# Raw-Bass kernel for gated cross-attention followed by a top-2 MoE: four-slot pipelined attention phase, batched routing, and a two-tile expert loop

A Trainium2 kernel in raw Bass, reviewed for correctness before it was run.

## The reference

~~~python
import numpy as np
import jax
import jax.numpy as jnp
def _softmax(x, axis=-1):
    return jax.nn.softmax(x, axis=axis)
def _gelu(x):
    return jax.nn.gelu(x, approximate=True)
def _silu(x):
    return jax.nn.silu(x)
def _sigmoid(x):
    return jax.nn.sigmoid(x)
def _layernorm(x, axis=-1, eps=1e-05):
    m = jnp.mean(x, axis=axis, keepdims=True)
    v = jnp.var(x, axis=axis, keepdims=True)
    return (x - m) / jnp.sqrt(v + eps)
def _scatter_add(tgt, idx, src, axis=0):
    return tgt.at[idx].add(src)
def _segment_sum(src, seg, n):
    return jax.ops.segment_sum(src, seg, n)
kernel_name = 'mk_flamingo_gated_d1_seqx_r8_fd40aa'
def setup_inputs(seed: int=0):
    np.random.seed(seed)
    _w = jnp.asarray
    def _rec_inputs():
        import jax
        import jax.numpy as jnp
        _rk = jax.random.key(seed)
        x = -0.0002928 + 1 * jax.random.normal(jax.random.fold_in(_rk, 1), (32, 128, 128), jnp.float32)
        _lenS = 128 - jax.random.randint(jax.random.fold_in(_rk, 7), (32,), 0, max(1, 128 // 4) + 1, jnp.int32)
        _lenS2 = 128 - jax.random.randint(jax.random.fold_in(_rk, 8), (32,), 0, max(1, 128 // 4) + 1, jnp.int32)
        _ctx_1024P = jax.random.normal(jax.random.fold_in(_rk, 11), (32, 16, 128), jnp.float32)
        _ctx_1024c = jax.random.dirichlet(jax.random.fold_in(_rk, 511), 0.3 * jnp.ones((16,), jnp.float32), (32, 128))
        _ctx_1024t = jnp.einsum('bsk,bkd->bsd', _ctx_1024c, _ctx_1024P)
        _ctx_1024t = _ctx_1024t * jax.lax.rsqrt(jnp.mean(jnp.square(_ctx_1024t)) + 1e-12) * 0.953939
        ctx_1024 = -1.39393e-06 + 0.999914 * (_ctx_1024t + 0.3 * jax.random.normal(jax.random.fold_in(_rk, 611), (32, 128, 128), jnp.float32))
        _g = jax.random.normal(jax.random.fold_in(_rk, 9001), (2, 1), jnp.float32)
        _g = jnp.sign(_g) * jnp.maximum(jnp.abs(_g), 1.0) + (_g == 0) * 1.0
        g_xattn = _g[0]
        g_ffn = _g[1]
        return (x, ctx_1024, g_xattn, g_ffn)
    x, ctx_1024, g_xattn, g_ffn = _rec_inputs()
    def _L0_xattn_setup():
        import jax, jax.numpy as jnp
        import numpy as np
        D_MODEL = 64
        N_HEADS = 8
        D_KEYS = D_MODEL // N_HEADS
        DIN = D_MODEL * 2
        DPROJ = D_KEYS * N_HEADS * 2
        B, L = (2, 256)
        key = jax.random.key(seed)
        ks = jax.random.split(key, 11)
        s_in = 1.0 / np.sqrt(DIN)
        s_out = 1.0 / np.sqrt(DPROJ)
        return {'queries': jax.random.normal(ks[0], (B, L, DIN), jnp.float32), 'keys': jax.random.normal(ks[1], (B, L, DIN), jnp.float32), 'values': jax.random.normal(ks[2], (B, L, DIN), jnp.float32), 'Wq': jax.random.normal(ks[3], (DPROJ, DIN), jnp.float32) * s_in, 'bq': jax.random.normal(ks[4], (DPROJ,), jnp.float32) * s_in, 'Wk': jax.random.normal(ks[5], (DPROJ, DIN), jnp.float32) * s_in, 'bk': jax.random.normal(ks[6], (DPROJ,), jnp.float32) * s_in, 'Wv': jax.random.normal(ks[7], (DPROJ, DIN), jnp.float32) * s_in, 'bv': jax.random.normal(ks[8], (DPROJ,), jnp.float32) * s_in, 'Wo': jax.random.normal(ks[9], (DIN, DPROJ), jnp.float32) * s_out, 'bo': jax.random.normal(ks[10], (DIN,), jnp.float32) * s_out}
    _L0_xattn_all = _L0_xattn_setup()
    _L0_xattn_in = {k: v for k, v in _L0_xattn_all.items() if k in ('Wq', 'bq', 'Wk', 'bk', 'Wv', 'bv', 'Wo', 'bo')}
    del _L0_xattn_all
    def _L0_ffn_setup():
        import jax, jax.numpy as jnp
        import numpy as np
        LN_EPS = 1e-05
        def _swiglu(h, w_gate_up, w_down):
            gu = h @ w_gate_up.T
            gate, up = jnp.split(gu, 2, axis=-1)
            return jax.nn.silu(gate) * up @ w_down.T
        key = jax.random.key(seed)
        ks = jax.random.split(key, 6)
        d_model, d_ff, E = (128, 512, 8)
        shared_d_ff = d_ff // 4
        routed_d_ff = d_ff - shared_d_ff
        B, S = (4, 256)
        x = jax.random.normal(ks[0], (B, S, d_model), dtype=jnp.float32)
        ln_gamma = jnp.ones((d_model,), jnp.float32)
        ln_beta = jnp.zeros((d_model,), jnp.float32)
        router_w = jax.random.normal(ks[1], (E, d_model), jnp.float32) * 0.02
        gate_up_w = jax.random.normal(ks[2], (E, 2 * routed_d_ff, d_model), jnp.float32) * (1.0 / np.sqrt(d_model))
        down_w = jax.random.normal(ks[3], (E, d_model, routed_d_ff), jnp.float32) * (1.0 / np.sqrt(routed_d_ff))
        shared_gate_up_w = jax.random.normal(ks[4], (2 * shared_d_ff, d_model), jnp.float32) * (1.0 / np.sqrt(d_model))
        shared_down_w = jax.random.normal(ks[5], (d_model, shared_d_ff), jnp.float32) * (1.0 / np.sqrt(shared_d_ff))
        return dict(x=x, ln_gamma=ln_gamma, ln_beta=ln_beta, router_w=router_w, gate_up_w=gate_up_w, down_w=down_w, shared_gate_up_w=shared_gate_up_w, shared_down_w=shared_down_w)
    _L0_ffn_all = _L0_ffn_setup()
    _L0_ffn_in = {k: v for k, v in _L0_ffn_all.items() if k in ('ln_gamma', 'ln_beta', 'router_w', 'gate_up_w', 'down_w', 'shared_gate_up_w', 'shared_down_w')}
    del _L0_ffn_all
    return {'x': x, 'ctx_1024': ctx_1024, 'g_xattn': g_xattn, 'g_ffn': g_ffn, 'L0_xattn_Wq': _L0_xattn_in['Wq'], 'L0_xattn_bq': _L0_xattn_in['bq'], 'L0_xattn_Wk': _L0_xattn_in['Wk'], 'L0_xattn_bk': _L0_xattn_in['bk'], 'L0_xattn_Wv': _L0_xattn_in['Wv'], 'L0_xattn_bv': _L0_xattn_in['bv'], 'L0_xattn_Wo': _L0_xattn_in['Wo'], 'L0_xattn_bo': _L0_xattn_in['bo'], 'L0_ffn_ln_gamma': _L0_ffn_in['ln_gamma'], 'L0_ffn_ln_beta': _L0_ffn_in['ln_beta'], 'L0_ffn_router_w': _L0_ffn_in['router_w'], 'L0_ffn_gate_up_w': _L0_ffn_in['gate_up_w'], 'L0_ffn_down_w': _L0_ffn_in['down_w'], 'L0_ffn_shared_gate_up_w': _L0_ffn_in['shared_gate_up_w'], 'L0_ffn_shared_down_w': _L0_ffn_in['shared_down_w']}
def reference(x, ctx_1024, g_xattn, g_ffn, L0_xattn_Wq, L0_xattn_bq, L0_xattn_Wk, L0_xattn_bk, L0_xattn_Wv, L0_xattn_bv, L0_xattn_Wo, L0_xattn_bo, L0_ffn_ln_gamma, L0_ffn_ln_beta, L0_ffn_router_w, L0_ffn_gate_up_w, L0_ffn_down_w, L0_ffn_shared_gate_up_w, L0_ffn_shared_down_w):
    import jax
    import jax.numpy as jnp
    def _L0_xattn_ref(queries, keys, values, Wq, bq, Wk, bk, Wv, bv, Wo, bo):
        import jax, jax.numpy as jnp
        import numpy as np
        D_MODEL = 64
        N_HEADS = 8
        D_KEYS = D_MODEL // N_HEADS
        DIN = D_MODEL * 2
        DPROJ = D_KEYS * N_HEADS * 2
        B, L = (2, 256)
        b, l, _ = queries.shape
        H, E = (N_HEADS, 2)
        q = (queries @ Wq.T + bq).reshape(b, l, -1, H, E)
        k = (keys @ Wk.T + bk).reshape(b, l, -1, H, E)
        v = (values @ Wv.T + bv).reshape(b, l, -1, H, E)
        scale = 1.0 / np.sqrt(E)
        scores = jnp.einsum('bnlhe,bnshe->bnhls', q, k)
        A = jax.nn.softmax(scale * scores, axis=-1)
        out = jnp.einsum('bnhls,bnshd->bnlhd', A, v)
        out = out.reshape(b, l, -1)
        return out @ Wo.T + bo
    def _L0_ffn_ref(x, ln_gamma, ln_beta, router_w, gate_up_w, down_w, shared_gate_up_w, shared_down_w):
        import jax, jax.numpy as jnp
        import numpy as np
        LN_EPS = 1e-05
        def _swiglu(h, w_gate_up, w_down):
            gu = h @ w_gate_up.T
            gate, up = jnp.split(gu, 2, axis=-1)
            return jax.nn.silu(gate) * up @ w_down.T
        B, S, D = x.shape
        E = router_w.shape[0]
        top_k = 2
        xt = x.reshape(-1, D)
        mu = jnp.mean(xt, axis=-1, keepdims=True)
        var = jnp.mean(jnp.square(xt - mu), axis=-1, keepdims=True)
        normed = (xt - mu) * jax.lax.rsqrt(var + LN_EPS) * ln_gamma + ln_beta
        logits = normed.astype(jnp.float32) @ router_w.T
        probs = jax.nn.softmax(logits, axis=-1)
        top_v, top_i = jax.lax.top_k(probs, top_k)
        gates = jax.nn.softmax(top_v, axis=-1)
        comb = jnp.sum(jax.nn.one_hot(top_i, E, dtype=gates.dtype) * gates[..., None], axis=1)
        out = jnp.zeros_like(normed)
        for e in range(E):
            y = _swiglu(normed, gate_up_w[e], down_w[e])
            out = out + comb[:, e, None] * y
        out = out + _swiglu(normed, shared_gate_up_w, shared_down_w)
        return out.reshape(B, S, D)
    x = x + jnp.tanh(g_xattn[0]) * _L0_xattn_ref(_layernorm(x, axis=-1), ctx_1024, ctx_1024, L0_xattn_Wq, L0_xattn_bq, L0_xattn_Wk, L0_xattn_bk, L0_xattn_Wv, L0_xattn_bv, L0_xattn_Wo, L0_xattn_bo)
    x = x + jnp.tanh(g_ffn[0]) * _L0_ffn_ref(_layernorm(x, axis=-1), L0_ffn_ln_gamma, L0_ffn_ln_beta, L0_ffn_router_w, L0_ffn_gate_up_w, L0_ffn_down_w, L0_ffn_shared_gate_up_w, L0_ffn_shared_down_w)
    return x
_drawn_inputs = setup_inputs
def setup_inputs(seed=0):
    import zlib
    import numpy as np
    out = dict(_drawn_inputs(seed))
    spreads = {'L0_ffn_ln_gamma': (1.0, 0.2), 'L0_ffn_ln_beta': (0.0, 0.1)}
    factors = {}
    for name, (base, spread) in spreads.items():
        noise = np.random.default_rng([zlib.crc32(name.encode()), seed]).standard_normal(out[name].shape)
        drawn = base * np.exp(spread * noise) if base else spread * noise
        out[name] = jnp.asarray(drawn.astype(out[name].dtype))
    for name, factor in factors.items():
        out[name] = (out[name] * factor).astype(out[name].dtype)
    return out
~~~

## The kernel

A first version; none has passed the check yet.

The kernel runs the whole gated layer on one core with hand-placed semaphores. A software pipeline over 32 tiles, four slots deep, does layernorm, QKV, the per-position 8x8 attention, the output projection, the second norm and the router logits, and spills x1, the transposed normed tile and the logits to DRAM. Routing is then computed for all tokens at once on the vector engine. A last loop handles two tiles per trip through eight experts and a shared expert, accumulating each tile in one PSUM bank.

~~~python
import numpy as np
import concourse.bass as bass
from concourse import mybir
from contextlib import ExitStack
FP32 = mybir.dt.float32
BF16 = mybir.dt.bfloat16
ALU = mybir.AluOpType
ACT = mybir.ActivationFunctionType
AX = mybir.AxisListType
B = 32
L = 128
D = 128
N, H, E2 = 8, 8, 2
NH = N * H
PAIRS = N * H * N
EPS = 1e-5
SM_SCALE = 1.0 / np.sqrt(E2)
EXPERTS = 8
F = 384
FS = 128
FC = F // 128
SLOTS = 4
FIRST, LAST = 3, 27
def attention_then_moe(nc, t):
    ctx = ExitStack()
    with ctx:
        def sb(name, shape, dt=FP32):
            return ctx.enter_context(nc.sbuf_tensor(name, shape, dt))
        def ps(name, shape, dt=FP32):
            return ctx.enter_context(nc.psum_tensor(name, shape, dt))
        def sem(name):
            return ctx.enter_context(nc.semaphore(name))
        def sems(name):
            return [sem(f"{name}{i}") for i in range(SLOTS)]
        x1_dram = nc.dram_tensor("x1_dram", [B, L, D], FP32).ap()
        nT_dram = nc.dram_tensor("nT_dram", [B, D, L], FP32).ap()
        lg_dram = nc.dram_tensor("lg_dram", [B, L, EXPERTS], FP32).ap()
        wq, wkv, wo = sb("wq_sb", [D, D]), sb("wkv_sb", [D, 2 * D]), sb("wo_sb", [D, D])
        bqkv_all = sb("bqkv_all", [L, 3 * D])
        bo_all = sb("bo_all", [L, D])
        gamma, beta = sb("gamma_sb", [D, 1]), sb("beta_sb", [D, 1])
        router = sb("router_sb", [D, EXPERTS])
        w_gu = sb("w_gu", [D, EXPERTS, 2 * F])
        w_dn = sb("w_dn", [128, EXPERTS * FC, D])
        ws_gu = sb("ws_gu", [D, 2 * FS])
        ws_dn = sb("ws_dn", [FS, D])
        gates_in = sb("gates_in", [L, 2])
        gates = sb("gates", [L, 2])
        ident = sb("ident", [128, 128])
        minus_half = sb("minus_half", [L, 1])
        def slots(name, shape):
            return [sb(f"{name}{i}", shape) for i in range(SLOTS)]
        xin, cin, xres = slots("xin", [L, D]), slots("cin", [L, D]), slots("xres", [L, D])
        stats, mv = slots("stats", [L, 6]), slots("mv", [L, 2])
        vareps, rstd, xn = slots("vareps", [L, 1]), slots("rstd", [L, 1]), slots("xn", [L, D])
        hcT = slots("hcT", [D, 2 * L])
        qkv = slots("qkv", [L, 3 * D])
        prod = slots("prod", [L, E2, PAIRS])
        smax = slots("smax", [L, NH])
        probs = slots("probs", [L, PAIRS])
        weighted = slots("weighted", [L, N, D])
        den, rden = slots("den", [L, NH]), slots("rden", [L, NH])
        attn, attnT = slots("attn", [L, D]), slots("attnT", [D, L])
        x1 = slots("x1_", [L, D])
        stats2, mv2 = slots("stats2_", [L, 6]), slots("mv2_", [L, 2])
        vareps2, rstd2, xhat = slots("vareps2_", [L, 1]), slots("rstd2_", [L, 1]), slots("xhat", [L, D])
        nT, lg = slots("nT", [D, L]), slots("lg", [L, EXPERTS])
        lg_all = sb("lg_all", [L, B, EXPERTS])
        comb = sb("comb", [L, B, EXPERTS])
        rt = [sb(f"rt{i}", [L, B, EXPERTS]) for i in range(4)]
        rs = [sb(f"rs{i}", [L, B]) for i in range(4)]
        iota_e = sb("iota_e", [L, EXPERTS])
        nTe = [sb(f"nTe{i}", [D, L]) for i in range(2)]
        x1e = [sb(f"x1e{i}", [L, D]) for i in range(2)]
        silu = [sb(f"silu{i}", [L, F]) for i in range(2)]
        hid = [sb(f"hid{i}", [L, F]) for i in range(2)]
        hidT = [sb(f"hidT{i}", [128, F]) for i in range(2)]
        out_sb = [sb(f"out_sb{i}", [L, D]) for i in range(2)]
        banks = [ps(f"bank{i}", [128, 512]) for i in range(4)]
        pairs = [ps(f"pair{i}", [128, 2, 512]) for i in range(2)]
        score_ps = banks[0:2]
        qkv_ps, xcT_ps = banks[2], banks[3]
        sum_ps, attnT_ps = pairs[0][:, 0, :], pairs[0][:, 1, :]
        oproj_ps, tail_ps = pairs[1][:, 0, :], pairs[1][:, 1, :]
        weights_in = sem("weights_in")
        bcast_in = sem("bcast_in")
        const_made = sem("const_made")
        ident_made = sem("ident_made")
        gates_done = sem("gates_done")
        bo_done = sem("bo_done")
        xc_in = sems("xc_in")
        xres_in = sems("xres_in")
        x1_out, nT_out, lg_out = sems("x1_out"), sems("nT_out"), sems("lg_out")
        stat_step = sem("stat_step")
        norm_step = sem("norm_step")
        xcT_ready = sem("xcT_ready")
        hcT_done = sem("hcT_done")
        qkv_ready = sem("qkv_ready")
        qkv_done = sem("qkv_done")
        prod0_done = sem("prod0_done")
        prod1_done = sem("prod1_done")
        scores_ready = sem("scores_ready")
        max_done = sem("max_done")
        shifted = sem("shifted")
        exp_done = sem("exp_done")
        den_done = sem("den_done")
        rden_done = sem("rden_done")
        weighted0_done = sem("weighted0_done")
        weighted1_done = sem("weighted1_done")
        sum_ready = sem("sum_ready")
        attn_done = sem("attn_done")
        attnT_ready = sem("attnT_ready")
        attnT_done = sem("attnT_done")
        oproj_ready = sem("oproj_ready")
        xres_done = sem("xres_done")
        x1_done = sem("x1_done")
        stat2_step = sem("stat2_step")
        norm2_step = sem("norm2_step")
        xhatT_ready = sem("xhatT_ready")
        nT_done = sem("nT_done")
        logits_ready = sem("logits_ready")
        lg_done = sem("lg_done")
        lg_in = sem("lg_in")
        route_step = sem("route_step")
        route_exp = sem("route_exp")
        comb_done = sem("comb_done")
        tile_in = [sem(f"tile_in{i}") for i in range(2)]
        gu_ready = sem("gu_ready")
        silu_done = sem("silu_done")
        hid_done = sem("hid_done")
        hidT_ready = sem("hidT_ready")
        hidT_done = sem("hidT_done")
        acc_ready = sem("acc_ready")
        out_done = sem("out_done")
        out_stored = [sem(f"out_stored{i}") for i in range(2)]
        block = ctx.enter_context(nc.Block())
        W_LOADS = 10
        class It:
            def __init__(self, i, r):
                self.i, self.r = i, r
            def of(self, off):
                return It(self.i, self.r + off)
            @property
            def slot(self):
                return self.r % SLOTS
            @property
            def b(self):
                return self.i * SLOTS + self.r
            def times(self, k, add=0):
                return self.i * (SLOTS * k) + (self.r * k + add)
            def round(self, k):
                return self.i * k + (self.r // SLOTS + 1) * k
            @property
            def inside(self):
                return not isinstance(self.i, int) or 0 <= self.b < B
        def scores_of(s, e):
            q = qkv[s][:, 0:D].rearrange("p (l h e) -> p l h e", l=N, h=H)[:, :, :, e]
            k = qkv[s][:, D:2 * D].rearrange("p (s h e) -> p h s e", s=N, h=H)[:, :, :, e]
            return (prod[s][:, e, :].rearrange("p (l h s) -> p l h s", l=N, h=H),
                    q.unsqueeze(3).broadcast_to([L, N, H, N]), k.unsqueeze(1).broadcast_to([L, N, H, N]))
        def weighted_of(s, e):
            p = probs[s][:, :].rearrange("p (l h s) -> p s l h", l=N, h=H)
            v = qkv[s][:, 2 * D:3 * D].rearrange("p (s h e) -> p s h e", s=N, h=H)[:, :, :, e]
            return (weighted[s][:, :, :].rearrange("p s (l h e) -> p s l h e", l=N, h=H)[:, :, :, :, e],
                    p, v.unsqueeze(2).broadcast_to([L, N, N, H]))
        spare = {}
        def own_wait(eng, semaphore, value):
            if not isinstance(value, int):
                if eng.engine not in spare:
                    spare[eng.engine] = eng.alloc_register(f"spare{len(spare)}")
                eng.reg_mov(spare[eng.engine], value)
                eng.wait_ge(ident_made, 1)
                value = spare[eng.engine]
            eng.wait_ge(semaphore, value)
        def every_iteration(eng, body):
            for b in range(-4, FIRST):
                body(It(0, b))
            with eng.Fori(0, (LAST - FIRST) // SLOTS) as i:
                for r in range(FIRST, FIRST + SLOTS):
                    body(It(i, r))
            for b in range(LAST, B + 2):
                body(It(0, b))
        @block.sync
        def _(sp):
            for dst, src in ((wq, t["wq"]), (wkv, t["wkv"]), (wo, t["wo"]),
                             (gamma, t["gamma"]), (beta, t["beta"]), (router, t["router"]),
                             (ws_gu, t["ws_gu"]), (ws_dn, t["ws_dn"])):
                sp.dma_start(dst[:, :], src).then_inc(weights_in, 16)
            sp.dma_start(w_gu[:, :, :], t["w_gu"]).then_inc(weights_in, 16)
            sp.dma_start(w_dn[:, :, :], t["w_dn"]).then_inc(weights_in, 16)
            def body(it):
                ld = it.of(4)
                if ld.inside:
                    if it.inside:
                        sp.wait_ge(norm_step, it.times(3, 3))
                        sp.wait_ge(xcT_ready, it.times(1, 1))
                    sp.dma_start(xin[ld.slot][:, :], t["x"][ld.b]).then_inc(xc_in[ld.slot], 16)
                    sp.dma_start(cin[ld.slot][:, :], t["ctx"][ld.b]).then_inc(xc_in[ld.slot], 16)
                if it.inside:
                    sp.dma_start(xres[it.slot][:, :], t["x"][it.b]).then_inc(xres_in[it.slot], 16)
                ta = it.of(-1)
                if ta.inside:
                    sp.wait_ge(x1_done, ta.times(1, 1))
                    sp.dma_start(x1_dram[ta.b], x1[ta.slot][:, :]).then_inc(x1_out[ta.slot], 16)
                ta = it.of(-2)
                if ta.inside:
                    sp.wait_ge(nT_done, ta.times(1, 1))
                    sp.dma_start(nT_dram[ta.b], nT[ta.slot][:, :]).then_inc(nT_out[ta.slot], 16)
                    sp.wait_ge(lg_done, ta.times(1, 1))
                    sp.dma_start(lg_dram[ta.b], lg[ta.slot][:, :]).then_inc(lg_out[ta.slot], 16)
            every_iteration(sp, body)
            for s in range(SLOTS):
                for done in (x1_out, nT_out, lg_out):
                    sp.wait_ge(done[s], 16 * (B // SLOTS))
            sp.dma_start(lg_all[:, :, :], lg_dram.rearrange("b l e -> l b e")).then_inc(lg_in, 16)
            def load_tile(i, k, first):
                if not first:
                    sp.wait_ge(out_done, 2 * i + k - 1)
                sp.dma_start(nTe[k][:, :], nT_dram[2 * i + k]).then_inc(tile_in[k], 16)
                sp.dma_start(x1e[k][:, :], x1_dram[2 * i + k]).then_inc(tile_in[k], 16)
            def store_tile(i, k):
                sp.wait_ge(out_done, 2 * i + k + 1)
                sp.dma_start(t["out"][2 * i + k], out_sb[k][:, :]).then_inc(out_stored[k], 16)
            load_tile(0, 0, True)
            load_tile(0, 1, True)
            with sp.Fori(1, B // 2) as i:
                for k in range(2):
                    load_tile(i, k, False)
                    store_tile(i - 1, k)
            store_tile(B // 2 - 1, 0)
            store_tile(B // 2 - 1, 1)
            for k in range(2):
                sp.wait_ge(out_stored[k], 16 * (B // 2))
        @block.gpsimd
        def _(pool):
            pool.memset(ident[:, :], 0.0).then_inc(const_made, 1)
            pool.memset(minus_half[:, :], -0.5).then_inc(const_made, 1)
            pool.wait_ge(const_made, 2)
            pool.affine_select(out=ident[:, :], in_=ident[:, :], compare_op=ALU.not_equal, fill=1.0, base=0,
                               pattern=[[-1, 128]], channel_multiplier=1).then_inc(ident_made, 1)
            for dst, src in ((bqkv_all[:, :], t["bqkv"]), (bo_all[:, :], t["bo"])):
                pool.dma_start(dst, src.broadcast_to([L, src.shape[-1]])).then_inc(bcast_in, 16)
            for k in range(2):
                pool.dma_start(gates_in[:, k:k + 1], t["g"][:, k:k + 1].broadcast_to([L, 1])).then_inc(bcast_in, 16)
            pool.wait_ge(bcast_in, 64)
            pool.wait_ge(gates_done, 1)
            pool.tensor_scalar(bo_all[:, :], bo_all[:, :], gates[:, 0:1], None, ALU.mult).then_inc(bo_done, 1)
            pool.wait_ge(bo_done, 1)
            def body(it):
                if it.of(1).inside:
                    s, n = it.of(1).slot, it.of(1)
                    pool.wait_ge(qkv_done, n.times(1, 1))
                    pool.tensor_tensor(*scores_of(s, 1), ALU.mult).then_inc(prod1_done, 1)
                if it.of(3).inside:
                    s, n = it.of(3).slot, it.of(3)
                    own_wait(pool, stat_step, n.times(2, 2))
                    pool.tensor_scalar(vareps[s][:, :], mv[s][:, 1:2], EPS, None, ALU.add).then_inc(norm_step, 1)
                    pool.wait_ge(norm_step, n.times(3, 1))
                    pool.tensor_tensor(rstd[s][:, :], vareps[s][:, :], minus_half[:, :], ALU.pow).then_inc(norm_step, 1)
                    own_wait(pool, norm_step, n.times(3, 2))
                    pool.tensor_scalar(xn[s][:, :], xin[s][:, :], mv[s][:, 0:1], rstd[s][:, 0:1],
                                       ALU.subtract, ALU.mult).then_inc(norm_step, 1)
                if it.inside:
                    s = it.slot
                    pool.wait_ge(exp_done, it.times(1, 1))
                    pool.tensor_tensor(*weighted_of(s, 1), ALU.mult).then_inc(weighted1_done, 1)
                    pool.wait_ge(xres_in[s], it.round(16))
                    pool.tensor_tensor(xres[s][:, :], xres[s][:, :], bo_all[:, :], ALU.add).then_inc(xres_done, 1)
                if it.of(-1).inside:
                    s, n = it.of(-1).slot, it.of(-1)
                    own_wait(pool, stat2_step, n.times(2, 2))
                    pool.tensor_scalar(vareps2[s][:, :], mv2[s][:, 1:2], 1.0 + EPS, EPS * EPS, ALU.mult, ALU.add)\
                        .then_inc(norm2_step, 1)
                    pool.wait_ge(norm2_step, n.times(3, 1))
                    pool.tensor_tensor(rstd2[s][:, :], vareps2[s][:, :], minus_half[:, :], ALU.pow).then_inc(norm2_step, 1)
                    own_wait(pool, norm2_step, n.times(3, 2))
                    pool.tensor_scalar(xhat[s][:, :], x1[s][:, :], mv2[s][:, 0:1], rstd2[s][:, 0:1],
                                       ALU.subtract, ALU.mult).then_inc(norm2_step, 1)
            every_iteration(pool, body)
        @block.tensor
        def _(pe):
            pe.wait_ge(weights_in, W_LOADS * 16)
            pe.wait_ge(ident_made, 1)
            def body(it):
                if it.of(-1).inside:
                    n = it.of(-1)
                    pe.wait_ge(attn_done, n.times(1, 1))
                    if n.of(-1).inside:
                        pe.wait_ge(attnT_done, n.times(1))
                    pe.transpose(attnT_ps[:, 0:128], attn[n.slot][:, :], ident[:, :]).then_inc(attnT_ready, 1)
                if it.of(-2).inside:
                    n = it.of(-2)
                    pe.wait_ge(norm2_step, n.times(3, 3))
                    if n.of(-1).inside:
                        pe.wait_ge(lg_done, n.times(1))
                    pe.transpose(tail_ps[:, 0:128], xhat[n.slot][:, :], ident[:, :]).then_inc(xhatT_ready, 1)
                if it.of(2).inside:
                    n = it.of(2)
                    pe.wait_ge(xc_in[n.slot], n.round(32))
                    pe.wait_ge(norm_step, n.times(3, 3))
                    if n.of(-1).inside:
                        pe.wait_ge(hcT_done, n.times(1))
                    pe.transpose(xcT_ps[:, 0:128], xn[n.slot][:, :], ident[:, :])
                    pe.transpose(xcT_ps[:, 128:256], cin[n.slot][:, :], ident[:, :]).then_inc(xcT_ready, 1)
                if it.of(1).inside:
                    n = it.of(1)
                    pe.wait_ge(prod0_done, n.times(1, 1))
                    pe.wait_ge(prod1_done, n.times(1, 1))
                    if n.of(-2).inside:
                        pe.wait_ge(shifted, n.times(1, -1))
                    pe.matmul(score_ps[n.r % 2][:, :], ident[:, :], prod[n.slot][:, 0, :], start=True, stop=False)
                    pe.matmul(score_ps[n.r % 2][:, :], ident[:, :], prod[n.slot][:, 1, :], start=False, stop=True)\
                        .then_inc(scores_ready, 1)
                if it.of(-1).inside:
                    n = it.of(-1)
                    pe.wait_ge(attnT_done, n.times(1, 1))
                    if n.of(-1).inside:
                        pe.wait_ge(x1_done, n.times(1))
                    pe.matmul(oproj_ps[:, 0:D], attnT[n.slot][:, :], wo[:, :], start=True, stop=True).then_inc(oproj_ready, 1)
                if it.of(-2).inside:
                    n = it.of(-2)
                    pe.wait_ge(nT_done, n.times(1, 1))
                    pe.matmul(tail_ps[:, 0:EXPERTS], nT[n.slot][:, :], router[:, :], start=True, stop=True)\
                        .then_inc(logits_ready, 1)
                if it.of(2).inside:
                    n = it.of(2)
                    pe.wait_ge(hcT_done, n.times(1, 1))
                    if n.of(-1).inside:
                        pe.wait_ge(qkv_done, n.times(1))
                    pe.matmul(qkv_ps[:, 0:D], hcT[n.slot][:, 0:L], wq[:, :], start=True, stop=True)
                    pe.matmul(qkv_ps[:, D:3 * D], hcT[n.slot][:, L:2 * L], wkv[:, :], start=True, stop=True).then_inc(qkv_ready, 1)
                if it.inside:
                    pe.wait_ge(weighted0_done, it.times(1, 1))
                    pe.wait_ge(weighted1_done, it.times(1, 1))
                    if it.of(-1).inside:
                        pe.wait_ge(attn_done, it.times(1))
                    for k in range(N):
                        last = pe.matmul(sum_ps[:, 0:D], ident[:, :], weighted[it.slot][:, k, :], start=(k == 0), stop=(k == N - 1))
                    last.then_inc(sum_ready, 1)
            every_iteration(pe, body)
            expert_list = [(w_gu[:, e, 0:F], w_gu[:, e, F:2 * F], [w_dn[:, e * FC + c, :] for c in range(FC)]) for e in range(EXPERTS)]
            expert_list.append((ws_gu[:, 0:FS], ws_gu[:, FS:2 * FS], [ws_dn[:, :]]))
            NE = len(expert_list)
            def gate_up(i, k, e, first):
                n = NE * k + e
                if e == 0:
                    pe.wait_ge(tile_in[k], 32 * (i + 1))
                if not (first and n < 2):
                    pe.wait_ge(hid_done, 2 * NE * i + n - 1)
                wg, wu, _ = expert_list[e]
                f = wg.shape[-1]
                pe.matmul(pairs[n % 2][:, 0, 0:f], nTe[k][:, :], wg, start=True, stop=True)
                pe.matmul(pairs[n % 2][:, 1, 0:f], nTe[k][:, :], wu, start=True, stop=True).then_inc(gu_ready, 1)
            def down(i, k, e, first):
                n = NE * k + e
                _, _, wd = expert_list[e]
                pe.wait_ge(hid_done, 2 * NE * i + n + 1)
                if not (first and n < 2):
                    pe.wait_ge(hidT_done, 2 * NE * i + n - 1)
                for c in range(len(wd)):
                    last = pe.transpose(banks[n % 2][:, c * 128:(c + 1) * 128], hid[n % 2][:, c * 128:(c + 1) * 128], ident[:, :])
                last.then_inc(hidT_ready, 1)
            def accumulate(i, k, e, first):
                n = NE * k + e
                _, _, wd = expert_list[e]
                acc = banks[2 + k][:, 0:D]
                pe.wait_ge(hidT_done, 2 * NE * i + n + 1)
                if e == 0 and not first:
                    pe.wait_ge(out_done, 2 * i + k - 1)
                for c in range(len(wd)):
                    last = pe.matmul(acc, hidT[n % 2][:, c * 128:(c + 1) * 128], wd[c],
                                     start=(e == 0 and c == 0), stop=(e == NE - 1 and c == len(wd) - 1))
                last.then_inc(acc_ready, 1)
            def tiles(i, first):
                for n in range(2 * NE):
                    gate_up(i, n // NE, n % NE, first)
                    if n >= 1:
                        down(i, (n - 1) // NE, (n - 1) % NE, first)
                    if n >= 2:
                        accumulate(i, (n - 2) // NE, (n - 2) % NE, first)
                down(i, 1, NE - 1, False)
                accumulate(i, 1, NE - 2, False)
                accumulate(i, 1, NE - 1, False)
            tiles(0, True)
            with pe.Fori(1, B // 2) as i:
                tiles(i, False)
        NE = EXPERTS + 1
        @block.scalar
        def _(act):
            act.wait_ge(bcast_in, 64)
            act.activation(gates[:, :], gates_in[:, :], ACT.Tanh).then_inc(gates_done, 1)
            act.wait_ge(weights_in, W_LOADS * 16)
            def body(it):
                if it.of(-1).inside:
                    n = it.of(-1)
                    act.wait_ge(attnT_ready, n.times(1, 1))
                    act.activation(attnT[n.slot][:, :], attnT_ps[:, 0:128], ACT.Copy).then_inc(attnT_done, 1)
                if it.of(-2).inside:
                    n = it.of(-2)
                    act.wait_ge(xhatT_ready, n.times(1, 1))
                    if n.of(-1).inside:
                        act.wait_ge(nT_out[n.of(-1).slot], n.of(-1).round(16))
                    act.activation(nT[n.slot][:, :], tail_ps[:, 0:128], ACT.Identity, bias=beta[:, 0:1], scale=gamma[:, 0:1])\
                        .then_inc(nT_done, 1)
                if it.of(2).inside:
                    n = it.of(2)
                    act.wait_ge(xcT_ready, n.times(1, 1))
                    act.activation(hcT[n.slot][:, :], xcT_ps[:, 0:256], ACT.Copy).then_inc(hcT_done, 1)
                if it.of(1).inside:
                    n = it.of(1)
                    act.wait_ge(shifted, n.times(1, 1))
                    act.activation(probs[n.slot][:, :], probs[n.slot][:, :], ACT.Exp, scale=SM_SCALE).then_inc(exp_done, 1)
            every_iteration(act, body)
            act.wait_ge(route_step, 2)
            act.activation(rt[1][:, :, :], rt[0][:, :, :], ACT.Exp).then_inc(route_exp, 1)
            act.wait_ge(route_step, ROUTE_GATE)
            act.activation(rs[3][:, :], rs[2][:, :], ACT.Exp).then_inc(route_exp, 1)
            def tiles(i, first):
                for n in range(2 * NE + 1):
                    if n < 2 * NE:
                        f = F if n % NE < EXPERTS else FS
                        act.wait_ge(gu_ready, 2 * NE * i + n + 1)
                        if not (first and n < 2):
                            act.wait_ge(hid_done, 2 * NE * i + n - 1)
                        act.activation(silu[n % 2][:, 0:f], pairs[n % 2][:, 0, 0:f], ACT.Silu).then_inc(silu_done, 1)
                    if n >= 1:
                        m = n - 1
                        f = F if m % NE < EXPERTS else FS
                        act.wait_ge(hidT_ready, 2 * NE * i + m + 1)
                        if not (first and m < 2):
                            act.wait_ge(acc_ready, 2 * NE * i + m - 1)
                        act.activation(hidT[m % 2][:, 0:f], banks[m % 2][:, 0:f], ACT.Copy).then_inc(hidT_done, 1)
            tiles(0, True)
            with act.Fori(1, B // 2) as i:
                tiles(i, False)
        @block.vector
        def _(dve):
            def body(it):
                def heads(ap):
                    return ap.rearrange("p (n e) -> p n e", e=E2)
                if it.of(-1).inside:
                    s, n = it.of(-1).slot, it.of(-1)
                    dve.wait_ge(sum_ready, n.times(1, 1))
                    dve.wait_ge(rden_done, n.times(1, 1))
                    dve.tensor_tensor(heads(attn[s][:, :]), heads(sum_ps[:, 0:D]), rden[s][:, :].unsqueeze(2).broadcast_to([L, NH, E2]),
                                      ALU.mult).then_inc(attn_done, 1)
                if it.of(1).inside:
                    s, n = it.of(1).slot, it.of(1)
                    dve.wait_ge(qkv_done, n.times(1, 1))
                    dve.tensor_tensor(*scores_of(s, 0), ALU.mult).then_inc(prod0_done, 1)
                if it.inside:
                    s = it.slot
                    dve.wait_ge(exp_done, it.times(1, 1))
                    dve.tensor_tensor(*weighted_of(s, 0), ALU.mult).then_inc(weighted0_done, 1)
                    dve.tensor_reduce(den[s][:, :], probs[s][:, :].rearrange("p (n s) -> p n s", s=N), AX.X, ALU.add).then_inc(den_done, 1)
                    dve.wait_ge(den_done, it.times(1, 1))
                    dve.reciprocal(rden[s][:, :], den[s][:, :]).then_inc(rden_done, 1)
                if it.of(1).inside:
                    s, n = it.of(1).slot, it.of(1)
                    by_s = score_ps[n.r % 2][:, :].rearrange("p (n s) -> p n s", s=N)
                    dve.wait_ge(scores_ready, n.times(1, 1))
                    dve.tensor_reduce(smax[s][:, :], by_s, AX.X, ALU.max).then_inc(max_done, 1)
                    dve.wait_ge(max_done, n.times(1, 1))
                    dve.tensor_tensor(probs[s][:, :].rearrange("p (n s) -> p n s", s=N), by_s,
                                      smax[s][:, :].unsqueeze(2).broadcast_to([L, NH, N]), ALU.subtract).then_inc(shifted, 1)
                if it.of(-1).inside:
                    s, n = it.of(-1).slot, it.of(-1)
                    dve.wait_ge(oproj_ready, n.times(1, 1))
                    dve.wait_ge(xres_done, n.times(1, 1))
                    if n.of(-1).inside:
                        dve.wait_ge(x1_out[n.of(-1).slot], n.of(-1).round(16))
                    dve.scalar_tensor_tensor(x1[s][:, :], oproj_ps[:, 0:D], gates[:, 0:1], xres[s][:, :], ALU.mult, ALU.add)\
                        .then_inc(x1_done, 1)
                    dve.wait_ge(x1_done, n.times(1, 1))
                    dve.bn_stats(stats2[s][:, :], x1[s][:, :]).then_inc(stat2_step, 1)
                    own_wait(dve, stat2_step, n.times(2, 1))
                    dve.bn_aggr(mv2[s][:, :], stats2[s][:, :]).then_inc(stat2_step, 1)
                if it.of(2).inside:
                    s, n = it.of(2).slot, it.of(2)
                    dve.wait_ge(qkv_ready, n.times(1, 1))
                    dve.tensor_tensor(qkv[s][:, :], qkv_ps[:, 0:3 * D], bqkv_all[:, :], ALU.add).then_inc(qkv_done, 1)
                if it.of(3).inside:
                    s, n = it.of(3).slot, it.of(3)
                    dve.wait_ge(xc_in[s], n.round(32))
                    dve.bn_stats(stats[s][:, :], xin[s][:, :]).then_inc(stat_step, 1)
                    own_wait(dve, stat_step, n.times(2, 1))
                    dve.bn_aggr(mv[s][:, :], stats[s][:, :]).then_inc(stat_step, 1)
                if it.of(-2).inside:
                    s, n = it.of(-2).slot, it.of(-2)
                    dve.wait_ge(logits_ready, n.times(1, 1))
                    if n.of(-1).inside:
                        dve.wait_ge(lg_out[n.of(-1).slot], n.of(-1).round(16))
                    dve.tensor_copy(lg[s][:, :], tail_ps[:, 0:EXPERTS]).then_inc(lg_done, 1)
            dve.wait_ge(gates_done, 1)
            dve.wait_ge(bcast_in, 64)
            every_iteration(dve, body)
            steps = [0]
            def step(ins):
                steps[0] += 1
                ins.then_inc(route_step, 1)
                dve.wait_ge(route_step, steps[0])
            def over_e(a):
                return a.unsqueeze(2).broadcast_to([L, B, EXPERTS])
            for e in range(EXPERTS):
                last = dve.memset(iota_e[:, e:e + 1], float(e - EXPERTS))
            iota = iota_e[:, :].unsqueeze(1).broadcast_to([L, B, EXPERTS])
            dve.wait_ge(lg_in, 16)
            step(dve.tensor_reduce(rs[0][:, :], lg_all[:, :, :], AX.X, ALU.max))
            step(dve.tensor_tensor(rt[0][:, :, :], lg_all[:, :, :], over_e(rs[0][:, :]), ALU.subtract))
            dve.wait_ge(route_exp, 1)
            step(dve.tensor_reduce(rs[0][:, :], rt[1][:, :, :], AX.X, ALU.add))
            step(dve.reciprocal(rs[1][:, :], rs[0][:, :]))
            step(dve.tensor_tensor(rt[0][:, :, :], rt[1][:, :, :], over_e(rs[1][:, :]), ALU.mult))
            def top(p, onehot, value, scratch, index):
                step(dve.tensor_reduce(value, p, AX.X, ALU.max))
                step(dve.tensor_tensor(scratch, p, over_e(value), ALU.is_equal))
                step(dve.tensor_tensor(scratch, scratch, iota, ALU.mult))
                step(dve.tensor_reduce(index, scratch, AX.X, ALU.min))
                step(dve.tensor_tensor(onehot, iota, over_e(index), ALU.is_equal))
            top(rt[0][:, :, :], rt[2][:, :, :], rs[0][:, :], rt[1][:, :, :], rs[2][:, :])
            step(dve.scalar_tensor_tensor(rt[3][:, :, :], rt[2][:, :, :], -2.0, rt[0][:, :, :], ALU.mult, ALU.add))
            top(rt[3][:, :, :], rt[0][:, :, :], rs[1][:, :], rt[1][:, :, :], rs[2][:, :])
            step(dve.tensor_tensor(rs[2][:, :], rs[1][:, :], rs[0][:, :], ALU.subtract))
            assert steps[0] == ROUTE_GATE
            dve.wait_ge(route_exp, 2)
            step(dve.tensor_scalar(rs[0][:, :], rs[3][:, :], 1.0, None, ALU.add))
            step(dve.reciprocal(rs[1][:, :], rs[0][:, :]))
            step(dve.tensor_tensor(rs[2][:, :], rs[1][:, :], rs[3][:, :], ALU.mult))
            step(dve.tensor_tensor(rt[1][:, :, :], rt[2][:, :, :], over_e(rs[1][:, :]), ALU.mult))
            step(dve.tensor_tensor(rt[3][:, :, :], rt[0][:, :, :], over_e(rs[2][:, :]), ALU.mult))
            dve.tensor_tensor(comb[:, :, :], rt[1][:, :, :], rt[3][:, :, :], ALU.add).then_inc(comb_done, 1)
            dve.wait_ge(comb_done, 1)
            def tiles(i, first):
                for n in range(2 * NE):
                    k, e = n // NE, n % NE
                    f = F if e < EXPERTS else FS
                    dve.wait_ge(silu_done, 2 * NE * i + n + 1)
                    if not (first and n < 2):
                        dve.wait_ge(hidT_ready, 2 * NE * i + n - 1)
                    if e < EXPERTS:
                        scale = comb[:, 2 * i + k, e:e + 1] if first else comb[:, :, :].rearrange("l b e -> l (b e)")[:, bass.ds((2 * i + k) * EXPERTS + e, 1)]
                        dve.scalar_tensor_tensor(hid[n % 2][:, 0:f], pairs[n % 2][:, 1, 0:f], scale, silu[n % 2][:, 0:f],
                                                 ALU.mult, ALU.mult).then_inc(hid_done, 1)
                    else:
                        dve.tensor_tensor(hid[n % 2][:, 0:f], pairs[n % 2][:, 1, 0:f], silu[n % 2][:, 0:f], ALU.mult).then_inc(hid_done, 1)
                    if n == NE + 2:
                        finish(i, 0, first)
                finish(i, 1, first)
            def finish(i, k, first):
                dve.wait_ge(acc_ready, 2 * NE * i + NE * (k + 1))
                if not first:
                    dve.wait_ge(out_stored[k], 16 * i)
                dve.scalar_tensor_tensor(out_sb[k][:, :], banks[2 + k][:, 0:D], gates[:, 1:2], x1e[k][:, :],
                                         ALU.mult, ALU.add).then_inc(out_done, 1)
            tiles(0, True)
            with dve.Fori(1, B // 2) as i:
                tiles(i, False)
ROUTE_GATE = 17
def kernel(**inputs):
    import concourse.bacc as bacc
    from concourse.bass_utils import run_bass_kernel_spmd
    a = {k: np.asarray(v) for k, v in inputs.items()}
    gu = a["L0_ffn_gate_up_w"]
    arrays = {
        "x": a["x"], "ctx": a["ctx_1024"],
        "g": np.concatenate([a["g_xattn"], a["g_ffn"]]).reshape(1, 2),
        "wq": a["L0_xattn_Wq"].T, "wkv": np.concatenate([a["L0_xattn_Wk"], a["L0_xattn_Wv"]]).T,
        "bqkv": np.concatenate([a["L0_xattn_bq"], a["L0_xattn_bk"], a["L0_xattn_bv"]]).reshape(1, 3 * D),
        "wo": a["L0_xattn_Wo"].T, "bo": a["L0_xattn_bo"].reshape(1, D),
        "gamma": a["L0_ffn_ln_gamma"].reshape(D, 1), "beta": a["L0_ffn_ln_beta"].reshape(D, 1),
        "router": a["L0_ffn_router_w"].T,
        "w_gu": gu.transpose(2, 0, 1),
        "w_dn": a["L0_ffn_down_w"].transpose(0, 2, 1).reshape(EXPERTS, FC, 128, D).transpose(2, 0, 1, 3).reshape(128, EXPERTS * FC, D),
        "ws_gu": a["L0_ffn_shared_gate_up_w"].T, "ws_dn": a["L0_ffn_shared_down_w"].T,
    }
    nc = bacc.Bacc("TRN2", target_bir_lowering=False, num_devices=1)
    fed, t = {}, {}
    for name, v in arrays.items():
        v = np.ascontiguousarray(v)
        fed[f"in_{name}"] = v
        t[name] = nc.dram_tensor(f"in_{name}", v.shape, mybir.dt.from_np(v.dtype), kind="ExternalInput").ap()
    t["out"] = nc.dram_tensor("out", [B, L, D], FP32, kind="ExternalOutput").ap()
    attention_then_moe(nc, t)
    r = run_bass_kernel_spmd(nc, [fed], core_ids=[0])
    return r.results[0]["out"]
~~~

## The check

The check is the build for the chip, then a run in the instruction-level simulator with its race detector on. The run must end, and the outputs must be finite and agree with the reference within bounds. The ways it can end:

A. it passes
B. a data race: two accesses to the same memory (SBUF, PSUM or DRAM) that nothing orders, a PSUM bank conflict among them
C. a semaphore race: a wait that different increments can meet, or an increment or clear that is not ordered with a wait and can change what the wait sees
D. deadlock or hang: instructions wait on each other for ever, whether the build finds the cycle, the simulator stops, or the run times out
E. NaN or inf turns up in an output or on the way
F. wrong values: finite, but they differ from the reference by more than the check allows
G. a read of memory that was never written or still holds another tile's data, or an access out of bounds
H. the build refuses the kernel: no space, an operand or instruction that the hardware rules do not allow, or a check of the builder such as low-precision accumulation
I. the chip stops the program with an error

## The review, before the run

**Loop bookkeeping.** `every_iteration` covers b = -4..2, then 6 trips of r = 3..6 (b = 3..26), then 27..33. `times(k, add)` gives k·b + add and `round(k)` gives k·(b//4 + 1), in both integer and symbolic form. In the loop the largest load index is 26 + 4 = 30 and the smallest lookback is 3 - 3 = 0, so `inside` being always true there is right. Slot and `n.r % 2` do not depend on i.

**Slot reuse, phase 1 (tile n against n+4).**
- `xin`, `cin`: SP waits `norm_step` 3n+3 and `xcT_ready` n+1. Both stats and cin readers are behind these. `xn` and `mv` follow through `xc_in`, then `stat_step`.
- `qkv`, `probs`, `weighted`: DVE waits `sum_ready`(n) at iteration n+1, which implies `weighted1_done`(n). The qkv rewrite comes at n+2.
- `prod`: DVE has waited `scores_ready`(n). Pool gets it through `qkv_done`(n+4).
- `x1`, `nT`, `lg`: each writer waits for the store of n-1, so the store of n-4 was waited for earlier. Pool's read of `x1` is behind `logits_ready`(n).
- `xres`: SP has already waited `x1_done`(n+2).

**PSUM banks.** All 8 are used.
- Score banks alternate behind `shifted` ≥ n-1.
- `qkv_ps`, `xcT_ps`, `sum_ps`, `attnT_ps` and `oproj_ps` each wait for the previous reader.
- `tail_ps` goes transpose, ACT read (`nT_done`), logits, DVE read (`lg_done`).
- Phase 3 starts behind `tile_in`, which SP issues only after all `x1_out`, `nT_out` and `lg_out` reach 128. Every old reader is finished by then.

**Expert loop.** There are 18 steps per trip.
- `gate_up` waits `hid_done` ≥ 18i+n-1, `down` waits `hidT_done` ≥ 18i+n-1, and the ACT copy waits `acc_ready` ≥ 18i+m-1. Each is the two-back user of its buffer.
- `acc` owns `banks[2 + k]` alone, so one `start` at e = 0, c = 0 is enough. Its reuse waits `out_done` ≥ 2i+k-1.
- `out_stored[k]` ends at 16·16 = 256 and `tile_in` at 512. Both match their waits.

**Deadlock.** A long same-iteration chain is PE xcT(b+2), ACT hcT, PE qkv, DVE qkv and stats(b+3), Pool norm(b+3) and weighted1(b), PE sum(b). It runs forward in every engine's program order. Other dependencies point to earlier iterations or earlier places. In phase 3, `finish(i, 0)` at n = 11 needs accumulate(8), which PE issues at n = 10.

**Routing.** The steps are 5 + 5 + 1 + 5 + 1 = 17 = `ROUTE_GATE`, and ACT's waits of 2 and 17 fit. Ties go to the lowest index, as in `top_k`. The `iota_e` memsets carry no increment. They are covered because later DVE steps increment and are waited on before the first read.

**Numerics.** The double norm collapses to v(1+eps) + eps², as coded. Weight layouts, (l h e) head order and the gate/up split match. Everything is fp32. A near-tie in the second expert could flip, but about 4096 tokens against errors near 1e-6 makes that unlikely.

**Space.** About 135 KiB per partition and about 70 semaphores.

**Doubtful places.**
- `own_wait` moves a symbolic value into one reused register, with a dummy `ident_made` wait in between. It is sound if the sequencer resolves the register in order. If a queued instruction read it late, the next `reg_mov` could change the value waited for.
- The expert scale is a register-addressed pointer scalar, `bass.ds((2 * i + k) * EXPERTS + e, 1)`. The builder must accept a dynamic address there.
- `ALU.pow` in a Pool `tensor_tensor` must be accepted by the builder.
- DVE and Pool write alternate fp32 elements of `weighted` at the same time. The bytes are disjoint, so only a detector that works on address ranges would object.

The least trusted place is `own_wait`, followed by the dynamic scalar. No missing order or miscount turned up, so the remaining risk lies mostly in what the builder accepts.

Chances: A 0.48, B 0.11, C 0.06, D 0.08, E 0.01, F 0.07, G 0.02, H 0.15, I 0.02.

Forecast: A.

## The result

The version passed the check.

## Why

Every buffer here is reused behind its last readers, by a direct wait or through a chain of waits and program order, and the counts hold through all three phases. The pass is the only run shown. Each slip below is worked out from the code and was not run.

**Trip arithmetic.** `times` and `round` give one formula for integer and symbolic trips. The prologue covers b = -4..2, six loop trips cover 3..26, and the epilogue covers 27..33. In the loop the farthest load is 26 + 4 = 30 and the lowest tile looked back to is 3 - 3 = 0, so `inside` may be always true there. With `FIRST` at 2 (and `LAST` moved to match), the lookback waits of the first trip would name tile -1, but their counts come to 0. With `FIRST` at 1, the `it.of(-2)` stages would run for a tile -1, which does not exist.

**Shared load semaphore.** `xin` and `cin` both add 16 to `xc_in[slot]`, and the readers use `round(32)`. SP refills the slot only after `sp.wait_ge(xcT_ready, it.times(1, 1))`, so only one pair is in flight per semaphore. With `round(16)`, increments from the two loads together could meet the wait before either had landed.

**A slot with writers on two engines.** `weighted[n]` is written by DVE and Pool and read by PE. DVE waits `sum_ready`(n) one iteration later. Pool's next write to that slot follows `exp_done`(n+4), which follows `shifted`(n+4), which DVE issues after that wait. The two writers touch alternate fp32 elements, and the race detector did not object.

**PSUM.** `tail_ps` serves two purposes per tile. The logits matmul waits `nT_done`, after ACT has read the transpose. The next transpose waits `lg_done`, after DVE has read the logits. Without that `lg_done` wait, nothing would order the last tile's transpose behind DVE's copy of the logits before it, and earlier transposes would rest on PE's wait for `attn_done`, which DVE raises after that copy in program order. In the expert phase each accumulator owns `banks[2 + k]`, while transposes go to `banks[n % 2]`. The Trainium skill's "PSUM — Partial Sum Buffer" says a first matmul clears the written-bits of its whole bank over the quadrants it writes. A transpose issued with that first-matmul flag into an accumulator's bank would therefore have lost the partial sums.

**Expert-loop reuse.** Waits of the form `18i + n - 1` mean that step n-2 is done, which matches two buffers. With `18i + n - 2` these waits would no longer cover the reader of the same buffer by themselves; the order would rest on the other waits and on PE's program order, which puts `down` of step n-2 before `gate_up` of step n.

**Place of `finish`.** DVE calls `finish(i, 0, first)` after step 11. It waits for `accumulate` of step 8, which PE issues after `down` of step 9, and that needs DVE's step 9. Step 9 is already behind DVE, so nothing is circular. Had the call stood after step 8, DVE would wait at `finish` with its step 9 still ahead of it in program order. PE would wait in `down` of step 9 for that step, with `accumulate` of step 8 behind it.

**DRAM spill.** SP waits 16 · 8 = 128 on each of the twelve slot semaphores before it reads `lg_dram`, `nT_dram` or `x1_dram`. The phase-3 loads that gate PE come after this, so the phase-1 PSUM readers are finished too.

**Routing.** The vector steps number 5 + 5 + 1 + 5 + 1 = 17, and ACT's second exponential waits for `ROUTE_GATE`. Each step is waited for before the next begins. The index is a minimum over `e - 8`, so ties take the lowest expert, as `top_k` does.

**Numerics.** With v the variance of x1, the two norms in a row reduce to scaling by the inverse root of v(1 + eps) + eps², as `vareps2` computes.

The pass also shows that the builder accepts `own_wait`'s register, the dynamic scalar address and `ALU.pow` on Pool. It does not show whether the filler wait in `own_wait` is needed, nor how near the outputs came to the bounds.

## On a chip

The routing compares probabilities after an `ACT.Exp`, and the Trainium skill's "ScalarE: Activation LUTs" reports measured exp errors of up to 165 ULP, so a near-tie between experts could fall differently on a chip; whether the simulator models that error is not shown. Whether the register that `own_wait` rewrites is read in time on the chip rests on nothing shown.

## The review in hindsight

The review forecast a pass, and that was right. What decided it was tracing each reuse to a wait on the last reader, such as `xres` through `x1_done`(n+2) and the accumulators through `out_done` ≥ 2i+k-1, together with the check that `finish(i, 0)` needs only work PE can already issue.

Its four doubtful places were all accepted: the reused register, the dynamic scalar address, `pow` on Pool and the interleaved writes to `weighted`. The code and pages could not settle these beforehand, so leaving 0.15 on the build and 0.11 on a data race was reasonable.

One gap is small. It put routing error near 1e-6 without considering the exponential that the comparison passes through. It also did not spell out why two loads sharing `xc_in[slot]` are safe, although SP's wait on `xcT_ready` closes that.

## What to carry to other kernels

In a hand-synchronised pipeline, write for each buffer its last reader on every engine, and find the wait that puts the next writer behind all of them, through a chain if need be. Where two DMAs share a semaphore, wait for their full sum and refill only after that sum has been consumed; the Trainium skill's "DMA: Bandwidth & Descriptors" explains why partial counts prove nothing. When an engine finishes one tile in the middle of the next, check that the work it waits for does not stand, in the other engine's order, behind something it has yet to produce.
